# A change to a kernel

A Trainium2 kernel in raw Bass. Each change is traced through the code before it is run; then its result is given, and at the end why.

## The inputs

From the reference program:

~~~python
kernel_name = 'mk_adaln_d2_jaxref_r8_d89cf4'
~~~

The reference program's inputs, by name, type and shape:

~~~text
L0_attn_x: float32 [8, 256, 128]
L0_attn_wq1: float32 [16, 128, 8]
L0_attn_wk1: float32 [16, 128, 8]
L0_attn_wq2: float32 [16, 128, 8]
L0_attn_wk2: float32 [16, 128, 8]
L0_attn_wv: float32 [16, 128, 8]
L0_attn_ln_gamma: float32 [128]
L0_attn_ln_beta: float32 [128]
L0_attn_lamb: float32 []
L0_ffn_wg: float32 [128, 16]
L0_ffn_bg: float32 [16]
L0_ffn_w1: float32 [16, 128, 32]
L0_ffn_b1: float32 [16, 32]
L0_ffn_w2: float32 [16, 32, 128]
L0_ffn_b2: float32 [16, 128]
L0_ffn_gamma: float32 [128]
L0_ffn_beta: float32 [128]
L0_c: float32 [8, 128]
L0_wmod: float32 [128, 768]
L1_attn_Wq: float32 [128, 128]
L1_attn_Wk: float32 [128, 128]
L1_attn_Wv: float32 [128, 128]
L1_attn_Wo: float32 [128, 128]
L1_attn_W_down_kv: float32 [128, 32]
L1_attn_W_up_k: float32 [32, 128]
L1_attn_W_up_v: float32 [32, 128]
L1_ffn_router_w: float32 [128, 8]
L1_ffn_router_b: float32 [8]
L1_ffn_sw1: float32 [128, 256]
L1_ffn_sb1: float32 [256]
L1_ffn_sw2: float32 [256, 128]
L1_ffn_sb2: float32 [128]
L1_ffn_rw1: float32 [8, 128, 256]
L1_ffn_rb1: float32 [8, 256]
L1_ffn_rw2: float32 [8, 256, 128]
L1_ffn_rb2: float32 [8, 128]
L1_c: float32 [8, 128]
L1_wmod: float32 [128, 768]
~~~

## The kernel

This version passes the check below. Parts that the changes do not touch are left out, as marked.

~~~python
import concourse.bass as bass
from concourse import mybir
from contextlib import ExitStack
F32 = mybir.dt.float32
F32R = mybir.dt.float32r
BF16 = mybir.dt.bfloat16
ALU = mybir.AluOpType
ACT = mybir.ActivationFunctionType
AX = mybir.AxisListType
B, T, C, H, HS = 8, 256, 128, 16, 8
NT = T // 128
G, J = 4, 4
E0, F0 = 16, 32
E1, F1 = 8, 256
NF0 = E0 * F0 // 128
NF1 = F1 // 128 + E1 * F1 // 128
# ... lines 17 to 33 left out
EARLY_AT, N_EARLY = spans(EARLY)
LATE_AT, N_LATE = spans(LATE)
ROWS_AT, N_ROWS = spans(ROWS)
def ds(i, n=1):
    return bass.ds(i, n)
def build(nc, x, early, late, rows, b2, wup, rb2, out):
    ctx = ExitStack()
    with ctx:
        scope = [ctx]
        def sb(name, shape, dt=F32):
            return scope[0].enter_context(nc.sbuf_tensor(name, shape, dt))
# ... lines 45 to 50 left out
        banks = [ctx.enter_context(nc.psum_tensor(f"bank{i}", [128, 512], F32)) for i in range(8)]
        ps_a, ps_b, ps_pv, ps_m = banks[0:2], banks[2:4], banks[4:6], banks[6:8]
# ... lines 53 to 55 left out
        def we(name, a=0, n=None):
            lo, hi = EARLY_AT[name]
            return w_early[:, lo + a:hi if n is None else lo + a + n]
        def wl(name, a=0, n=None):
            lo, hi = LATE_AT[name]
            return w_late[:, lo + a:hi if n is None else lo + a + n]
        def wr(name):
            lo, hi = ROWS_AT[name]
            return w_rows[0:1, lo:hi]
        ident = we("ident")
        ones = sb("ones", [128, 512])
        zeros = sb("zeros", [8, 512])
        x_all = sb("x_all", [128, B * NT, C])
        h2t = sb("h2t", [128, B * T])
        silu = sb("silu", [128, 2 * B])
        silu_t = sb("silu_t", [128, 2 * B])
        mod_c = sb("mod_c", [128, 8, B])
# ... lines 73 to 103 left out
        wrec = sb("wrec", [128, 2 * C])
# ... lines 105 to 138 left out
        s_st = [sem(f"stack_loaded{g}") for g in range(G)]
        s_mrow = [sem(f"max_rows_loaded{g}") for g in range(G)]
# ... lines 141 to 183 left out
        s_g = sem("hidden_done")
        s_ge = sem("gelu_done")
        s_gs = sem("routing_gpsimd")
        s_mask = sem("mask_done")
        s_hm = sem("hidden_masked")
        s_z = sem("z_done")
        s_zst, s_zmv, s_zeps, s_zrs, s_zn = (sem(f"z_{n}") for n in ("stats", "meanvar", "eps", "rstd", "normal"))
# ... lines 191 to 196 stand in the diff
        xn3 = sb("xn3", [128, NT, C])
# ... lines 198 to 209 stand in the diff
        o1 = sb("o1", [128, NT, C])
        o1t = sb("o1t", [128, T])
        yg = sb("yg", [128, NT, C])
        c_w = sem("weights_folded")
        c_wp = sem("weights_products")
        c_s, c_clip, c_mul, c_max = sem("scores1"), sem("clipped"), sem("decayed"), sem("max1")
        c_exp, c_pt, c_ev = sem("exp1"), sem("exp_turned"), sem("exp_turned_copied")
        c_pv = sem("pv1")
        c_ot, c_otr, c_ok = sem("pv1_copied"), sem("pv1_turned"), sem("pv1_turned_copied")
        c_ln = [[sem(f"ln1_{i}_{n}") for n in ("stats", "meanvar", "eps", "rstd", "normal")] for i in range(2)]
        c_xt, c_ht = sem("x1_turned"), sem("h1_ready")
        c_qk, c_qhi, c_khi, c_lo = sem("qk1"), sem("q1_high"), sem("k1_high"), sem("qk1_low")
        c_v, c_vs, c_vc = sem("v1"), sem("v1_staged"), sem("v1_spread")
        c_st = [sem(f"stack1_loaded{g}") for g in range(G)]
        c_rc, c_o, c_oT, c_ots = sem("inverse1"), sem("o1_ready"), sem("o1_turned"), sem("o1_turned_copied")
# ... lines 225 to 230 stand in the diff
        eq1 = sb("eq1", [128, B * NT, E1])
        pick1 = sb("pick1", [128, B * NT, E1])
        cols1 = [sb(f"cols1_{i}", [128, B * NT]) for i in range(2)]
# ... lines 234 to 240 stand in the diff
        f_h, f_ge = sem("hidden1"), sem("gelu1")
        f_wc = sem("weights_batch")
        f_se = sem("second_layer")
        f_acc = sem("sum_steps")
        f_out = sem("out_written")
# ... lines 246 to 253 stand in the diff
            [("oT1", -1, s_ok, 4, 1), ("oT2", -1, s_ok, 4, 2), ("h2T", -2, s_h2, 1, 0), ("oT3", -1, s_ok, 4, 3),
             ("k", 1, s_klo, 1, 0), ("oT0", 0, s_ok, 4, 0)]]
        def wait_emptied(pe, bank, name, b, orders=ORDER_M):
            order = orders[bank]
            at = [u[0] for u in order].index(name)
            for back in range(1, 2 * len(order)):
                k, it = (at - back) % len(order), b + (at - back) // len(order)
                _, off, s, per, which = order[k]
                if isinstance(it, int) and not 0 <= it + off < B:
                    continue
                pe.wait_ge(s, per * (it + off) + which + 1)
                return
        def has(b, off):
            return not isinstance(b, int) or 0 <= b + off < B
        def run_loop(eng, body, aside=lambda: None, past=1, first=lambda: None, last=lambda: None):
            body(-1)
            first()
            body(0)
            aside()
            for b in range(1, 1 + past):
                body(b)
            with eng.Fori(1 + past, B - 1) as b:
                body(b)
            for b in range(B - 1, B + past):
                if b == B + past - 1:
                    last()
                body(b)
        def over_pairs(eng, body):
            with eng.Fori(0, B // 2 - 1) as pair:
                for i in range(2):
                    body(2 * pair + i, i)
            body(B - 2, 0)
            body(B - 1, 1, last=True)
        def ge(eng, s, value, least=1):
            if not isinstance(value, int) or value >= least:
                eng.wait_ge(s, value)
# ... lines 290 to 302 left out
        def _(sp):
            sp.dma_start(w_early[:, :], early).then_inc(s_in, 16)
            sp.dma_start(x_all[:, :, :], x).then_inc(s_xin, 16)
            sp.dma_start(w_rows[:, :], rows).then_inc(s_rows, 16)
            sp.dma_start(w_late[:, :], late).then_inc(s_late, 16)
            for b in range(B):
                sp.dma_start(b2t[E0 * b:E0 * b + E0, :], b2).then_inc(s_b2, 16)
            sp.dma_start(wup_s[:, :], wup).then_inc(s_small, 16)
            sp.dma_start(rb2_s[:, :], rb2).then_inc(s_small, 16)
            sp.wait_ge(s_const, 4)
            for g in range(G):
                sp.dma_start(stack[3::16, g, 1, :, :].bitcast(F32),
                             ones[0:8, :].rearrange("p (w t) -> p w t", w=2)).then_inc(s_st[g], 16)
            def load_stack(b, g):
                if g == 0:
                    sp.wait_ge(s_klo, b + 1)
                    sp.wait_ge(s_qlo, b + 1)
                ge(sp, s_b_full, 32 * b - 24 + 8 * g)
                rows_g = slice(32 * g, 32 * g + 32)
                for part, src in ((0, hl[rows_g, 2:0:-1]), (1, hl[rows_g, 2:4]), (2, hl[rows_g, 0:2])):
                    sp.dma_start(stack[part::4, g, :, :, :].bitcast(F32), src.bitcast(F32)).then_inc(s_st[g], 16)
                sp.dma_start(stack[3::16, g, 0, :, :].bitcast(F32),
                             zeros[:, :].rearrange("p (w t) -> p w t", w=2)).then_inc(s_st[g], 16)
            def load_max(b, g):
                sp.wait_ge(s_mcp, 4 * b + g + 1)
                sp.dma_start(stack[3::16, g, 0, :, :].bitcast(F32),
# ... lines 329 to 343 left out
            run_loop(sp, body, past=2)
            def load_stack1(b, g):
                if g == 0:
                    sp.wait_ge(c_lo, b + 1)
                ge(sp, c_s, 16 * b - 12 + 4 * g)
                rows_g = slice(32 * g, 32 * g + 32)
                for part, src in ((0, hl1[rows_g, 2:0:-1]), (1, hl1[rows_g, 2:4]), (2, hl1[rows_g, 0:2]),
                                  (3, hl1[rows_g, 0:4:3])):
                    sp.dma_start(stack1[part::4, g, :, :].bitcast(F32), src.bitcast(F32)).then_inc(c_st[g], 16)
            def body1(b):
                if has(b, 0):
                    load_stack1(b, 3)
# ... lines 356 to 362 stand in the diff
            sp.wait_ge(f_out, 16 * B)
        @block.gpsimd
        def _(gp):
            gp.memset(zeros[:, :], 0.0).then_inc(s_const, 1)
            gp.memset(ones[:, :], 1.0).then_inc(s_const, 1)
            gp.memset(half[:, :], -0.5).then_inc(s_setg, 1)
# ... lines 369 to 391 left out
            def body(b):
# ... lines 393 to 400 left out
                if has(b, -1):
# ... lines 402 to 404 left out
                    gp.tensor_tensor(prod[:, :, :, :, :].rearrange("p g w t (j d) -> p (g w t j) d", d=HS),
                                     ok[:, :, :, :, :, 0:HS].rearrange("p g w t j d -> p (g w t j) d"),
                                     rs[:, :, :, :].rearrange("p g w x -> p (g w x)").unsqueeze(2).broadcast_to(
                                         [128, G * 2 * NT * J, HS]), ALU.mult).then_inc(s_pr, 1)
                    gp.wait_ge(s_pr, c + 1)
                    ge(gp, s_ln[1][4], c)
                    gp.tensor_tensor(o_t[:, :, :].rearrange("p t (g x) -> p g t x", g=G), prod[:, :, 0, :, :],
# ... lines 412 to 428 left out
            def rows_in():
# ... lines 430 to 435 left out
                for b in range(B):
                    ins = gp.tensor_scalar(b2m[:, b, :], b2t[:, :], wl("blocks", b, 1), None, ALU.mult)
                ins.then_inc(s_gs, 1)
            gp.wait_ge(s_xin, 16)
            run_loop(gp, body, rows_in, past=2, first=rows_out)
            def turn_back(b, i):
                gp.tensor_copy(h2c[:, i, :], h2t[:, ds(T * b, T)]).then_inc(s_h2c, 1)
            def experts0(b, i, last=False):
                if not last:
# ... lines 445 to 450 left out
                gp.tensor_tensor(zg[:, i, :, :], zn[:, i, :, :], tabs[:, ds(b), 2, :].broadcast_to([128, NT, C]),
                                 ALU.mult).then_inc(s_zg, 1)
                gp.wait_ge(s_zg, b + 1)
                gp.tensor_tensor(zb[:, i, :, :], zg[:, i, :, :], tabs[:, ds(b), 3, :].broadcast_to([128, NT, C]),
                                 ALU.add).then_inc(s_zb, 1)
                gp.wait_ge(s_zb, b + 1)
                gp.tensor_tensor(x_all[:, ds(NT * b, NT), :], x_all[:, ds(NT * b, NT), :], zb[:, i, :, :],
# ... lines 458 to 461 left out
            def inverse_std1(i, b):
                gp.wait_ge(c_ln[i][1], b + 1)
                gp.tensor_tensor(rstd1[i][:, :], meanvar1[i][:, :, 1], eps_c[:, :], ALU.add).then_inc(c_ln[i][2], 1)
                gp.wait_ge(c_ln[i][2], b + 1)
                gp.tensor_tensor(rstd1[i][:, :], rstd1[i][:, :], half[:, :], ALU.pow).then_inc(c_ln[i][3], 1)
            def spread_v1(b, part):
                gp.wait_ge(c_vs, b + 1)
# ... lines 469 to 472 left out
            def body1(b):
                for u in range(H):
                    if has(b, 0):
                        n = 16 * b + u
                        gp.wait_ge(c_clip, n + 1)
                        ge(gp, c_exp, n - 3)
                        gp.tensor_tensor(dec[:, u % 4, :], clip[:, u % 2, :], wl("decay"), ALU.mult).then_inc(c_mul, 1)
                    if u == 0 and has(b, 1):
                        inverse_std1(0, b + 1)
                    if u == 4 and has(b, 0):
# ... lines 483 to 489 stand in the diff
                        for p in range(2):
                            for w in range(2):
                                g = 2 * p + w
                                ins = gp.tensor_tensor(
                                    o1[:, :, 32 * g:32 * g + 32].rearrange("p t (j d) -> p t j d", d=HS),
# ... lines 495 to 509 stand in the diff
            with gp.Fori(1, B // 2) as pair:
                for i in range(2):
                    b = 2 * pair + i
                    gp.wait_ge(f_se, NT * (b - 1))
                    hold(gp)
                    gp.tensor_copy(w9c[:, i, :], w9t[:, ds(T * b, T)]).then_inc(f_wc, 1)
        @block.scalar
        def _(act):
            act.wait_ge(s_in, 16)
            nc.scalar.activation(silu_t[:, :], we("ct"), ACT.Exp, scale=-1.0).then_inc(s_seta, 1)
            def exp_fill(b, r, j):
# ... lines 521 to 524 left out
                nc.scalar.activation(probs[:, r % 2, j, :], ps_b[j % 2][:, :], ACT.Exp,
                                     scale=SCALE0).then_inc(s_exp, 1)
            def copy_pv(b, g):
                act.wait_ge(s_pv, 8 * b + 2 * g + 2)
                ge(act, s_otr, 4 * b + g - 1)
                nc.scalar.activation(ot[:, g % 2, :], ps_pv[g % 2][:, :], ACT.Copy).then_inc(s_ot, 1)
            def copy_turned(b, g):
# ... lines 532 to 534 left out
                src = ps_m[1][:, :].rearrange("p (x j e) -> p x j e", j=J, e=32)[:, :, :, 0:HS + 1]
                nc.scalar.activation(ok[:, g, :, :, :, :].rearrange("p w t j d -> p (w t) j d"), src,
                                     ACT.Copy).then_inc(s_ok, 1)
            def copy_max(b, g):
                act.wait_ge(s_mtr, 4 * b + g + 1)
                ge(act, s_mrow[g], 16 * b)
                nc.scalar.activation(mrow[:, g, :], ps_m[0][0:8, :], ACT.Copy).then_inc(s_mcp, 1)
            def body(b):
                for u in range(8):
                    bb, off, r = b_round(b, u)
                    pb, poff, pr = pv_round(b, u)
                    for j in range(2):
                        if has(b, off):
# ... lines 548 to 552 left out
                    for j in range(2, 4):
                        if has(b, off):
# ... lines 555 to 559 left out
                    if u == 4 and has(b, -2):
                        act.wait_ge(s_h2p, b - 1)
                        nc.scalar.activation(h2t[:, ds(T * (b - 2), T)], ps_m[1][:, 0:T], ACT.Identity,
                                             scale=mod_c[:, 3, ds(b - 2)], bias=mod_c[:, 2, ds(b - 2)]).then_inc(s_h2, 1)
                    if u == 3 and has(b, 1):
                        act.wait_ge(s_xt, b + 2)
                        ge(act, s_v, b + 1)
                        nc.scalar.activation(ht[:, :], ps_m[0][:, 0:T], ACT.Identity, scale=mod_c[:, 1, ds(b + 1)],
                                             bias=mod_c[:, 0, ds(b + 1)]).then_inc(s_ht, 1)
                    if u == 5 and has(b, 1):
                        act.wait_ge(s_q, b + 2)
                        for g in range(G):
                            ge(act, s_st[g], 64 * (b + 1) + 16, 17)
                        nc.scalar.activation(hl[:, 2, :, :].rearrange("p w t -> p (w t)"), ps_m[0][:, :],
                                             ACT.Copy).then_inc(s_qhi, 1)
                        act.wait_ge(s_k, b + 2)
                        nc.scalar.activation(hl[:, 1, :, :].rearrange("p w t -> p (w t)"), ps_m[1][:, :],
                                             ACT.Copy).then_inc(s_khi, 1)
                    if u == 6 and has(b, 1):
                        act.wait_ge(s_v, b + 2)
                        ge(act, s_vc, 2 * b + 2)
                        nc.scalar.activation(vs[:, :, :, :].rearrange("p t h d -> p (t h d)"), ps_m[0][:, 0:T],
                                             ACT.Copy).then_inc(s_vs, 1)
            def gelu(n):
                f, c = n % NF0, n // NF0
                act.wait_ge(s_g, n + 1)
                nc.scalar.activation(h1[:, f, c * 512:(c + 1) * 512], ps_b[n % 2][:, :], ACT.Gelu,
                                     bias=wl("b1", f, 1)).then_inc(s_ge, 1)
            def before_last():
                act.wait_ge(c_wp, 1)
                nc.scalar.activation(wlat[:, :], ps_a[1][0:32, 0:C], ACT.Copy).then_inc(c_w, 1)
# ... lines 591 to 594 left out
                nc.scalar.activation(wrec[:, :], ps_a[1][:, C:3 * C], ACT.Copy).then_inc(c_w, 1)
                for n in range(6, 12):
                    gelu(n)
            def spreading():
                nc.scalar.activation(spread[:, :].rearrange("p (r f) -> p r f", f=F0),
                                     ident.unsqueeze(2).broadcast_to([128, 128, F0]), ACT.Copy).then_inc(s_gs, 1)
            run_loop(act, body, past=2, first=spreading, last=before_last)
            act.wait_ge(s_r, 2)
            nc.scalar.activation(lg[:, :, :], lg[:, :, :], ACT.Exp).then_inc(s_rexp, 1)
# ... lines 604 to 606 left out
            nc.scalar.activation(route[:, :], ps_a[1][:, 0:T], ACT.Copy).then_inc(s_rtc, 1)
            def body1(b):
                for u in range(H):
                    h, off = at(u, 3)
                    if has(b, off):
                        n = 16 * (b + off) + h
                        act.wait_ge(c_max, n + 1)
                        ge(act, c_pt, n - 1)
                        for t in range(NT):
                            ins = nc.scalar.activation(prob1[:, h % 2, t * T:(t + 1) * T], dec[:, h % 4, t * T:(t + 1) * T],
                                                       ACT.Exp, bias=negmax1[:, h % 4, t:t + 1])
                        ins.then_inc(c_exp, 1)
                    h, off = at(u, 4)
                    if has(b, off):
                        n = 16 * (b + off) + h
                        act.wait_ge(c_pt, n + 1)
                        if h % 4 == 0:
# ... lines 624 to 649 stand in the diff
                        nc.scalar.activation(hl1[:, 2, :], ps_m[1][:, 0:T], ACT.Copy).then_inc(c_qhi, 1)
                        nc.scalar.activation(hl1[:, 1, :], ps_m[1][:, T:2 * T], ACT.Copy).then_inc(c_khi, 1)
                    if u == 7 and has(b, 1):
                        act.wait_ge(c_v, b + 2)
# ... lines 654 to 674 stand in the diff
                for k in range(2):
                    f = 2 * f2 + k
# ... lines 677 to 683 stand in the diff
        @block.vector
        def _(dve):
            steps = [0]
            def link(ins):
                steps[0] += 1
                ins.then_inc(s_set, 1)
                dve.wait_ge(s_set, steps[0])
# ... lines 691 to 697 left out
            mods = ps_m[0][:, 0:8 * B].rearrange("p (k b) -> p k b", b=B)
            link(nc.vector.tensor_copy(mod_c[:, 0::2, :], mods[:, 0::2, :]))
            link(nc.vector.tensor_scalar(mod_c[:, 1::2, :], mods[:, 1::2, :], 1.0, None, ALU.add))
            def gates():
                dve.wait_ge(s_setp, 2)
                flat = lambda t: t[:, :, :].rearrange("p a c -> p (a c)")
                link(nc.vector.tensor_copy(flat(gate8), ps_a[0][0:8, :]))
# ... lines 705 to 712 left out
                link(nc.vector.tensor_copy(lam_c[:, 0:1], ps_b[0][:, 0:1]))
                link(nc.vector.tensor_scalar(lam_c[:, 1:2], lam_c[:, 0:1], -1.0, 1.0, ALU.mult, ALU.add))
                link(nc.vector.tensor_copy(flat(gam8), ps_a[1][0:8, :]))
# ... lines 716 to 731 left out
            def take_max(b, u, j):
                n = 32 * b + 4 * u + j
                dve.wait_ge(s_a_full, n + 1)
                nc.vector.tensor_reduce(negmax[:, u // 2, u % 2, :, j],
                                        ps_a[j % 2][:, :].rearrange("p (t k) -> p t k", t=NT), AX.X, ALU.max,
# ... lines 737 to 800 left out
            def fold():
                dve.wait_ge(s_late, 16)
                nc.vector.tensor_tensor(wkv[:, :], wl("wkt"), wl("wvt"), ALU.add).then_inc(c_w, 1)
# ... lines 804 to 858 left out
            def experts0(b, i, last=False):
                dve.wait_ge(s_z, b + 1)
                for t in range(NT):
                    ins = nc.vector.bn_stats(zst[:, i, t, :], ps_pv[i][:, t * C:(t + 1) * C])
# ... lines 863 to 868 left out
                if not last:
                    mask_hidden(b + 1, 1 - i)
                dve.wait_ge(s_zrs, b + 1)
                for t in range(NT):
                    ins = nc.vector.tensor_scalar(zn[:, i, t, :], ps_pv[i][:, t * C:(t + 1) * C],
# ... lines 874 to 879 left out
            def ln_stats1(i, b):
                for t in range(NT):
                    ins = nc.vector.bn_stats(stats1[i][:, t, :],
                                             x_all[:, ds(NT * b + t), :].rearrange("p a c -> p (a c)"))
                ins.then_inc(c_ln[i][0], 1)
                dve.wait_ge(c_ln[i][0], b + 1)
# ... lines 886 to 888 left out
                ins.then_inc(c_ln[i][1], 1)
            def normalise1(i, b, dst):
                dve.wait_ge(c_ln[i][3], b + 1)
                for t in range(NT):
                    ins = nc.vector.tensor_scalar(dst[:, t, :].unsqueeze(1), x_all[:, ds(NT * b + t), :],
                                                  meanvar1[i][:, t, 0:1], rstd1[i][:, t:t + 1], ALU.subtract, ALU.mult)
                ins.then_inc(c_ln[i][4], 1)
            def body1(b):
                for u in range(H):
                    if has(b, 0):
# ... lines 899 to 901 left out
                        nc.vector.tensor_scalar(clip[:, u % 2, :], ps_a[u % 2][:, :], -CLAMP / SCALE1, CLAMP / SCALE1,
                                                ALU.max, ALU.min).then_inc(c_clip, 1)
                    h, off = at(u, 2)
                    if has(b, off):
                        n = 16 * (b + off) + h
                        dve.wait_ge(c_mul, n + 1)
                        ge(dve, c_exp, n - 3)
                        nc.vector.tensor_reduce(negmax1[:, h % 4, :], dec[:, h % 4, :].rearrange("p (t k) -> p t k", t=NT),
                                                AX.X, ALU.max, negate=True).then_inc(c_max, 1)
                    if u == 0 and has(b, 1):
                        ge(dve, c_ln[0][4], b + 1)
                        ln_stats1(0, b + 1)
# ... lines 914 to 920 stand in the diff
                                             ok1[:, :, :, :, :, HS].rearrange("p a w t j -> p (a w t j)")
                                             ).then_inc(c_rc, 1)
                    if u == 6 and has(b, 1):
                        dve.wait_ge(c_khi, b + 2)
                        for lo, hi, part in ((0, 2, 0), (3, 1, 1)):
# ... lines 926 to 946 stand in the diff
                ins.then_inc(f_r, 1)
# ... lines 948 to 954 stand in the diff
            dve.wait_ge(f_exp, 1)
            step1(nc.vector.tensor_reduce(cols1[0][:, :], lg1[:, :, :], AX.X, ALU.add))
            step1(nc.vector.reciprocal(cols1[0][:, :], cols1[0][:, :]))
            step1(nc.vector.tensor_tensor(lg1[:, :, :], lg1[:, :, :], over1(cols1[0]), ALU.mult))
            for k in range(2):
                src = [lg1, sc1][k]
# ... lines 961 to 965 left out
                if k == 0:
                    step1(nc.vector.scalar_tensor_tensor(flat2(sc1), flat2(pick1), -4.0, flat2(lg1), ALU.mult, ALU.add))
            step1(nc.vector.tensor_tensor(flat2(pick1), flat2(pick1), flat2(eq1), ALU.add))
            step1(nc.vector.tensor_tensor(w9[:, :, 0:E1], pick1[:, :, :], lg1[:, :, :], ALU.mult))
            step1(nc.vector.memset(w9[:, :, E1:E1 + 1], 1.0))
# ... lines 971 to 973 left out
            def token_tile(c, i, t):
                base = ACC_STEPS * (NT * (c + 1) + t)
                k = [0]
                w = lambda e: w9[:, ds(NT * c + t), e]
# ... lines 978 to 984 left out
                expert = lambda e: [[ps_a[0], ps_a[1]], [ps_m[0], ps_m[1]]][t][e // 4][:, e % 4 * C:(e % 4 + 1) * C]
                link1(nc.vector.tensor_scalar(acc[:, t, 0, :], expert(0), w(0), None, ALU.mult))
                for e in range(1, E1):
# ... lines 988 to 991 left out
                link1(nc.vector.tensor_tensor(acc[:, t, 0, :], acc[:, t, 1, :], ps_pv[t][:, 0:C], ALU.add))
                then()
                link1(nc.vector.tensor_tensor(tile(acc[:, t, 1, :]), tile(acc[:, t, 0, :]), tabs[:, ds(c), 5, :], ALU.mult))
                then()
                link1(nc.vector.tensor_tensor(x_all[:, ds(NT * c + t), :], tile(acc[:, t, 1, :]), x_all[:, ds(NT * c + t), :],
                                              ALU.add))
                assert k[0] == ACC_STEPS
            with dve.Fori(0, B // 2) as pair:
                for i in range(2):
                    for t in range(NT):
                        token_tile(2 * pair + i, i, t)
        @block.tensor
        def _(pe):
            mm = nc.tensor.matmul
            pe.wait_ge(s_in, 16)
            pe.wait_ge(s_set, 3)
            for l in range(2):
                for i, chunk in enumerate((0, 1, 3, 4)):
# ... lines 1010 to 1021 left out
            mm(ps_a[1][0:8, :], ones[0:1, 0:8], wr("gammas"), start=True, stop=True).then_inc(s_setp, 1)
            mm(ps_b[0][:, 0:1], ones[0:1, 0:128], wr("lamb"), start=True, stop=True).then_inc(s_setp, 1)
# ... lines 1024 to 1062 left out
            def turn_pv(b, g, it):
                wait_emptied(pe, 1, f"oT{g}", it)
# ... lines 1065 to 1069 left out
            def turn(bank, src, s):
                for t in range(NT):
                    ins = nc.tensor.transpose(ps_m[bank][:, t * 128:(t + 1) * 128], src[:, t, :], ident)
                ins.then_inc(s, 1)
# ... lines 1074 to 1078 left out
            def body(b):
                for u in range(8):
                    bb, off, r = b_round(b, u)
# ... lines 1082 to 1101 left out
                    if u == 3 and has(b, 1):
                        wait_emptied(pe, 0, "xT", b)
# ... lines 1104 to 1139 left out
            def before_last():
# ... lines 1141 to 1143 left out
                mm(ps_a[1][0:32, 0:C], wl("wdown"), wkv[:, :], start=True, stop=True).then_inc(c_wp, 1)
# ... lines 1145 to 1147 left out
                mm(ps_a[1][:, C:3 * C], wlat[:, :], wup_s[:, :], start=True, stop=True).then_inc(c_wp, 1)
# ... lines 1149 to 1166 left out
            def mask(b, i):
                for f in range(NF0):
                    ins = mm([ps_a, ps_b][i][f // 2][:, f % 2 * T:(f % 2 + 1) * T],
                             spread[:, ds((E0 * b + 4 * f) * F0, 128)], selb[:, :], start=True, stop=True)
                ins.then_inc(s_mask, 1)
            def experts0(b, i, last=False):
                if not last:
# ... lines 1174 to 1177 left out
                for t in range(NT):
                    o = ps_pv[i][:, t * C:(t + 1) * C]
                    for f in range(NF0):
                        mm(o, hm[:, i, f, t * 128:(t + 1) * 128], wl("w2", f * C, C), start=(f == 0), stop=False)
                    mm(o, sel[:, t * 128:(t + 1) * 128], b2m[:, ds(b), :].rearrange("p a c -> p (a c)"),
                       start=False, stop=False)
                    ins = mm(o, h2c[:, i, t * 128:(t + 1) * 128], ident, start=False, stop=True)
# ... lines 1185 to 1188 left out
            def scores1(b, h):
# ... lines 1190 to 1192 left out
                ge(pe, c_clip, n - 1)
                rows_j = slice(32 * j, 32 * j + 32)
                for t in range(NT):
                    ins = mm(ps_a[h % 2][:, t * T:(t + 1) * T], stack1[rows_j, g, 0, t * 128:(t + 1) * 128],
                             stack1[rows_j, g, 1, :], start=True, stop=True)
                ins.then_inc(c_s, 1)
            def turn_exp(b, h):
                n = 16 * b + h
                pe.wait_ge(c_exp, n + 1)
                ge(pe, c_ev, n - 1)
                for k in range(NT):
                    for t in range(NT):
                        ins = nc.tensor.transpose(ps_b[h % 2][:, k * T + t * 128:k * T + (t + 1) * 128],
                                                  prob1[:, h % 2, t * T + k * 128:t * T + (k + 1) * 128], ident)
                ins.then_inc(c_pt, 1)
            def pv1(b, r):
                pe.wait_ge(c_ev, 16 * b + 4 * r + 4)
# ... lines 1210 to 1212 left out
                for k in range(NT):
                    for j in range(J):
                        ins = mm(ps_pv[r // 2][32 * j:32 * j + 32, r % 2 * T:(r % 2 + 1) * T], v32[:, k, J * r + j, :],
                                 probt[:, r % 2, j, k * T:(k + 1) * T], start=(k == 0), stop=(k == NT - 1))
                ins.then_inc(c_pv, 1)
            def body1(b):
                for u in range(H):
                    if has(b, 0):
                        scores1(b, u)
                    h, off = at(u, 4)
                    if has(b, off):
                        turn_exp(b + off, h)
# ... lines 1225 to 1231 stand in the diff
                            for k in range(2 * NT):
# ... lines 1233 to 1276 stand in the diff
                if i >= 2:
                    pe.wait_ge(f_wtc, i - 1)
# ... lines 1279 to 1292 stand in the diff
                pe.wait_ge(f_acc, ACC_STEPS * (NT * c + t + 1))
                shared = ps_pv[t][:, 0:C]
                mm(shared, w9c[:, i, t * 128:(t + 1) * 128], rb2_s[:, :], start=True, stop=False)
                for f in range(NF1):
                    lhs = hid[:, i, f, t * 128:(t + 1) * 128]
                    e = (f - 2) // 2
# ... lines 1299 to 1313 stand in the diff
            chunk(B - 1, 1, last=True)
def layout(i):
    import numpy as np
    f = {k: np.asarray(v) for k, v in i.items()}
    heads = lambda w: w.transpose(1, 0, 2).reshape(C, H * HS)
    tiles = lambda w, n: w.reshape(n, 128, -1).transpose(1, 0, 2).reshape(128, -1)
# ... lines 1320 to 1326 left out
    l = {"wg": f["L0_ffn_wg"], "w1": f["L0_ffn_w1"].transpose(1, 0, 2).reshape(C, E0 * F0),
# ... lines 1328 to 1330 left out
         "wq": f["L1_attn_Wq"], "wkt": f["L1_attn_Wk"].T, "wvt": f["L1_attn_Wv"].T, "wo": f["L1_attn_Wo"],
         "wdown": f["L1_attn_W_down_kv"], "router": f["L1_ffn_router_w"],
         "w1b": np.concatenate([f["L1_ffn_sw1"], f["L1_ffn_rw1"].transpose(1, 0, 2).reshape(C, E1 * F1)], 1),
         "b1b": np.concatenate([f["L1_ffn_sb1"], f["L1_ffn_rb1"].reshape(-1)]).reshape(NF1, 128).T,
         "w2b": np.concatenate([tiles(f["L1_ffn_sw2"], 2), tiles(f["L1_ffn_rw2"].reshape(E1 * F1, C), NF1 - 2)], 1),
         "decay": tiles(decay, NT)}
    r = {"gammas": np.concatenate([f[f"L0_{n}"] for n in ("attn_ln_gamma", "attn_ln_beta", "ffn_gamma", "ffn_beta")]),
         "lamb": f["L0_attn_lamb"].reshape(1), "bg": f["L0_ffn_bg"], "rb": f["L1_ffn_router_b"]}
# ... lines 1339 to 1356 left out
~~~

## The check

Each version is built for the chip and then run in the instruction-level simulator with its race detector on. The run must end, and the outputs must be finite and agree with the reference within bounds. A version can fail by a data race, a semaphore race, a deadlock, NaN or inf, wrong values, a read of memory that it has not written, or a refusal by the build. The simulator fills memory that was never written with NaN and refuses most reads of bytes that still belong to an earlier tile.

## Change 1, to the kernel above

~~~diff
--- before.py
+++ after.py
@@ -191,6 +191,11 @@
         s_h2c = sem("h2_copied")
         s_zg, s_zb, s_zx = sem("z_gamma"), sem("z_beta"), sem("z_added")
         new_scope()
+        stack1 = sb("stack1", [128, G, 2, T], F32R)
+        clip = sb("clip", [128, 2, NT * T])
+        dec = sb("dec", [128, 4, NT * T])
+        prob1 = sb("prob1", [128, 2, NT * T])
+        probt = sb("probt", [128, 2, J, NT * T])
         stats1 = [sb(f"stats1_{i}", [128, NT, 6]) for i in range(2)]
         meanvar1 = [sb(f"meanvar1_{i}", [128, NT, 2]) for i in range(2)]
         rstd1 = [sb(f"rstd1_{i}", [128, NT]) for i in range(2)]
@@ -198,12 +203,7 @@
         xn4 = sb("xn4", [128, NT, C])
         ht1 = sb("ht1", [128, T])
         hl1 = sb("hl1", [128, 4, T], F32R)
-        stack1 = sb("stack1", [128, G, 2, T], F32R)
-        clip = sb("clip", [128, 2, NT * T])
-        dec = sb("dec", [128, 4, NT * T])
         negmax1 = sb("negmax1", [128, 4, NT])
-        prob1 = sb("prob1", [128, 2, NT * T])
-        probt = sb("probt", [128, 2, J, NT * T])
         ot1 = sb("ot1", [128, 2, 2 * T])
         ok1 = sb("ok1", [128, 2, 2, NT, J, HS + 1])
         rs1 = sb("rs1", [128, 2, 2, NT, J])
@@ -225,6 +225,7 @@
         c_y, c_yg, c_x = sem("y"), sem("y_gated"), sem("x3_ready")
         c_h4p, c_h4 = sem("h4_turned"), sem("h4_ready")
         new_scope()
+        hid = sb("hid", [128, 2, NF1, T])
         lg1 = sb("lg1", [128, B * NT, E1])
         sc1 = sb("sc1", [128, B * NT, E1])
         key1 = sb("key1", [128, B * NT, E1])
@@ -234,7 +235,6 @@
         w9 = sb("w9", [128, B * NT, E1 + 1])
         w9t = sb("w9t", [E1 + 1, B * T])
         w9c = sb("w9c", [E1 + 1, 2, T])
-        hid = sb("hid", [128, 2, NF1, T])
         acc = sb("acc", [128, 2, 2, C])
         f_lg, f_r, f_exp = sem("logits1"), sem("routing1_vector"), sem("routing1_exp")
         f_wt, f_wtc = sem("weights_turned"), sem("weights_turned_copied")
@@ -246,8 +246,8 @@
         def at(u, lag):
             return (u - lag, 0) if u >= lag else (u - lag + H, -1)
         ORDER_1 = [
-            [("xT", 1, c_ht, 1, 0), ("v", 1, c_vs, 1, 0), ("oT", -1, c_ots, 1, 0), ("h4T", -1, c_h4, 1, 0)],
-            [("t1", -1, c_ok, 2, 1), ("qk", 1, c_lo, 1, 0), ("y", -1, c_yg, 1, 0), ("t0", 0, c_ok, 2, 0)]]
+            [("h4T", -2, c_h4, 1, 0), ("xT", 1, c_ht, 1, 0), ("v", 1, c_vs, 1, 0), ("oT", -1, c_ots, 1, 0)],
+            [("qk", 1, c_lo, 1, 0), ("t1", -1, c_ok, 2, 1), ("y", -1, c_yg, 1, 0), ("t0", 0, c_ok, 2, 0)]]
         ORDER_M = [
             [("mT3", -1, s_mcp, 4, 3), ("mT0", 0, s_mcp, 4, 0), ("xT", 1, s_ht, 1, 0), ("mT1", 0, s_mcp, 4, 1),
              ("q", 1, s_qlo, 1, 0), ("mT2", 0, s_mcp, 4, 2), ("v", 1, s_vs, 1, 0)],
@@ -356,7 +356,7 @@
                 if has(b, 1):
                     for g in range(3):
                         load_stack1(b + 1, g)
-            run_loop(sp, body1)
+            run_loop(sp, body1, past=2)
             with sp.Fori(0, B) as b:
                 sp.wait_ge(f_acc, ACC_STEPS * NT * (b + 2))
                 sp.dma_start(out[:, ds(NT * b, NT), :], x_all[:, ds(NT * b, NT), :]).then_inc(f_out, 16)
@@ -483,7 +483,7 @@
                         spread_v1(b, 0)
                     if u == 5 and has(b, 0):
                         spread_v1(b, 1)
-                    if u == 6 and has(b, -1):
+                    if u == 9 and has(b, -1):
                         c = b - 1
                         gp.wait_ge(c_rc, c + 1)
                         ge(gp, c_oT, c)
@@ -495,15 +495,15 @@
                                     ok1[:, p, w, :, :, 0:HS],
                                     rs1[:, p, w, :, :].unsqueeze(3).broadcast_to([128, NT, J, HS]), ALU.mult)
                         ins.then_inc(c_o, 1)
-                    if u == 10 and has(b, -1):
+                    if u == 14 and has(b, -1):
                         c = b - 1
                         gp.wait_ge(c_yg, c + 1)
                         gp.tensor_tensor(x_all[:, ds(NT * c, NT), :], x_all[:, ds(NT * c, NT), :], yg[:, :, :],
                                          ALU.add).then_inc(c_x, 1)
-                    if u == 11 and has(b, -1):
+                    if u == 15 and has(b, -1):
                         inverse_std1(1, b - 1)
             gp.wait_ge(s_zx, B)
-            run_loop(gp, body1)
+            run_loop(gp, body1, past=2)
             gp.wait_ge(f_wtc, 4)
             for i in range(2):
                 gp.tensor_copy(w9c[:, i, :], w9t[:, T * i:T * (i + 1)]).then_inc(f_wc, 1)
@@ -624,26 +624,31 @@
                             ge(act, c_pv, 4 * (b + off) + h // 4 - 1)
                         nc.scalar.activation(probt[:, h // 4 % 2, h % 4, :], ps_b[h % 2][:, :],
                                              ACT.Copy).then_inc(c_ev, 1)
-                    for p, tick, off in ((0, 12, 0), (1, 4, -1)):
+                    for p, tick, off in ((0, 13, 0), (1, 5, -1)):
                         if u == tick and has(b, off):
                             c = b + off
                             act.wait_ge(c_pv, 4 * c + 2 * p + 2)
                             ge(act, c_otr, 2 * c + p - 1)
                             nc.scalar.activation(ot1[:, p, :], ps_pv[p][:, :], ACT.Copy).then_inc(c_ot, 1)
-                        if u == tick + 1 and has(b, off):
-                            c = b + off
+                    for p, tick in ((0, 0), (1, 8)):
+                        if u == tick and has(b, -1):
+                            c = b - 1
                             act.wait_ge(c_otr, 2 * c + p + 1)
                             if p == 0:
                                 ge(act, c_o, c)
                             src = ps_m[1][:, :].rearrange("p (x j e) -> p x j e", j=J, e=32)[:, :, :, 0:HS + 1]
                             nc.scalar.activation(ok1[:, p, :, :, :, :].rearrange("p w t j d -> p (w t) j d"), src,
                                                  ACT.Copy).then_inc(c_ok, 1)
+                    if u == 2 and has(b, -2):
+                        act.wait_ge(c_h4p, b - 1)
+                        nc.scalar.activation(h2t[:, ds(T * (b - 2), T)], ps_m[0][:, 0:T], ACT.Identity,
+                                             scale=mod_c[:, 7, ds(b - 2)], bias=mod_c[:, 6, ds(b - 2)]).then_inc(c_h4, 1)
                     if u == 3 and has(b, 1):
                         act.wait_ge(c_xt, b + 2)
                         ge(act, c_v, b + 1)
                         nc.scalar.activation(ht1[:, :], ps_m[0][:, 0:T], ACT.Identity, scale=mod_c[:, 5, ds(b + 1)],
                                              bias=mod_c[:, 4, ds(b + 1)]).then_inc(c_ht, 1)
-                    if u == 6 and has(b, 1):
+                    if u == 5 and has(b, 1):
                         act.wait_ge(c_qk, b + 2)
                         for g in range(G):
                             ge(act, c_st[g], 64 * (b + 1))
@@ -654,21 +659,10 @@
                         ge(act, c_vc, 2 * b + 2)
                         nc.scalar.activation(vs[:, :, :, :].rearrange("p t h d -> p (t h d)"), ps_m[0][:, 0:T],
                                              ACT.Copy).then_inc(c_vs, 1)
-                    if u == 8 and has(b, -1):
+                    if u == 12 and has(b, -1):
                         act.wait_ge(c_oT, b)
                         ge(act, c_y, b - 1)
                         nc.scalar.activation(o1t[:, :], ps_m[0][:, 0:T], ACT.Copy).then_inc(c_ots, 1)
-                    if u == 15 and has(b, -1):
-                        act.wait_ge(c_h4p, b)
-                        nc.scalar.activation(h2t[:, ds(T * (b - 1), T)], ps_m[0][:, 0:T], ACT.Identity,
-                                             scale=mod_c[:, 7, ds(b - 1)], bias=mod_c[:, 6, ds(b - 1)]).then_inc(c_h4, 1)
-            run_loop(act, body1)
-            act.wait_ge(f_r, 2)
-            nc.scalar.activation(lg1[:, :, :], lg1[:, :, :], ACT.Exp).then_inc(f_exp, 1)
-            for i in range(4):
-                act.wait_ge(f_wt, i + 1)
-                nc.scalar.activation(w9t[:, 512 * i:512 * (i + 1)], ps_pv[i % 2][0:E1 + 1, :],
-                                     ACT.Copy).then_inc(f_wtc, 1)
             def gelus(c, i, f2):
                 n = 9 * c + f2
                 act.wait_ge(f_h, n + 1)
@@ -677,7 +671,19 @@
                     ins = nc.scalar.activation(hid[:, i, f, :], ps_b[(i + f2) % 2][:, k * T:(k + 1) * T], ACT.Gelu,
                                                bias=wl("b1b", f, 1))
                 ins.then_inc(f_ge, 1)
-            with act.Fori(0, B // 2) as pair:
+            def before_last1():
+                for f2 in range(NF1 // 2):
+                    gelus(0, 0, f2)
+            run_loop(act, body1, past=2, last=before_last1)
+            act.wait_ge(f_r, 2)
+            nc.scalar.activation(lg1[:, :, :], lg1[:, :, :], ACT.Exp).then_inc(f_exp, 1)
+            for i in range(4):
+                act.wait_ge(f_wt, i + 1)
+                nc.scalar.activation(w9t[:, 512 * i:512 * (i + 1)], ps_pv[i % 2][0:E1 + 1, :],
+                                     ACT.Copy).then_inc(f_wtc, 1)
+            for f2 in range(NF1 // 2):
+                gelus(1, 1, f2)
+            with act.Fori(1, B // 2) as pair:
                 for i in range(2):
                     for f2 in range(NF1 // 2):
                         gelus(2 * pair + i, i, f2)
@@ -914,7 +920,7 @@
                     if u == 1 and has(b, 1):
                         ge(dve, c_xt, b + 1)
                         normalise1(0, b + 1, xn3)
-                    if u == 5 and has(b, -1):
+                    if u == 9 and has(b, -1):
                         dve.wait_ge(c_ok, 2 * b)
                         ge(dve, c_o, b - 1)
                         nc.vector.reciprocal(rs1[:, :, :, :, :].rearrange("p a w t j -> p (a w t j)"),
@@ -926,21 +932,21 @@
                             ins = nc.vector.tensor_tensor(hl1[:, lo, :], ps_m[1][:, part * T:(part + 1) * T],
                                                           hl1[:, hi, :].bitcast(F32), ALU.subtract)
                         ins.then_inc(c_lo, 1)
-                    if u == 9 and has(b, -1):
+                    if u == 14 and has(b, -1):
                         dve.wait_ge(c_y, b)
                         ge(dve, c_x, b - 1)
                         nc.vector.tensor_tensor(yg[:, :, :], ps_m[1][:, 0:T].rearrange("p (t c) -> p t c", t=NT),
                                                 tabs[:, ds(b - 1), 4, :].broadcast_to([128, NT, C]),
                                                 ALU.mult).then_inc(c_yg, 1)
-                    if u == 11 and has(b, -1):
+                    if u == 15 and has(b, -1):
                         dve.wait_ge(c_x, b)
                         ge(dve, c_ln[1][4], b - 1)
                         ln_stats1(1, b - 1)
-                    if u == 12 and has(b, -1):
-                        ge(dve, c_h4p, b - 1)
-                        normalise1(1, b - 1, xn4)
+                    if u == 0 and has(b, -2):
+                        ge(dve, c_h4p, b - 2)
+                        normalise1(1, b - 2, xn4)
             dve.wait_ge(s_zx, B)
-            run_loop(dve, body1)
+            run_loop(dve, body1, past=2)
             steps[0] = 0
             def step1(ins):
                 steps[0] += 1
@@ -948,7 +954,7 @@
                 dve.wait_ge(f_r, steps[0])
             over1 = lambda t: t[:, :].unsqueeze(2).broadcast_to([128, B * NT, E1])
             iota1 = wl("iota", 0, E1).unsqueeze(1).broadcast_to([128, B * NT, E1])
-            dve.wait_ge(f_lg, 1)
+            dve.wait_ge(f_lg, 2)
             logits = ps_a[0][:, 0:B * NT * E1].rearrange("p (a e) -> p a e", e=E1)
             step1(nc.vector.tensor_reduce(cols1[0][:, :], logits, AX.X, ALU.max))
             step1(nc.vector.tensor_tensor(lg1[:, :, :], logits, over1(cols1[0]), ALU.subtract))
@@ -1225,7 +1231,37 @@
                     for r, tick, off in ((0, 8, 0), (1, 12, 0), (2, 0, -1), (3, 4, -1)):
                         if u == tick and has(b, off):
                             pv1(b + off, r)
-                    for p, tick, off in ((0, 13, 0), (1, 5, -1)):
+                    if u == 1 and has(b, -2):
+                        wait_emptied(pe, 0, "h4T", b, ORDER_1)
+                        pe.wait_ge(c_ln[1][4], b - 1)
+                        turn(0, xn4, c_h4p)
+                    if u == 2 and has(b, 1):
+                        wait_emptied(pe, 0, "xT", b, ORDER_1)
+                        pe.wait_ge(c_ln[0][4], b + 2)
+                        turn(0, xn3, c_xt)
+                    if u == 4 and has(b, 1):
+                        wait_emptied(pe, 1, "qk", b, ORDER_1)
+                        pe.wait_ge(c_ht, b + 2)
+                        mm(ps_m[1][:, 0:T], wl("wq"), ht1[:, :], start=True, stop=True)
+                        mm(ps_m[1][:, T:2 * T], wrec[:, 0:C], ht1[:, :], start=True, stop=True).then_inc(c_qk, 1)
+                    if u == 5 and has(b, 1):
+                        wait_emptied(pe, 0, "v", b, ORDER_1)
+                        for t in range(NT):
+                            ins = mm(ps_m[0][:, t * C:(t + 1) * C], ht1[:, t * 128:(t + 1) * 128], wrec[:, C:2 * C],
+                                     start=True, stop=True)
+                        ins.then_inc(c_v, 1)
+                    if u == 11 and has(b, -1):
+                        wait_emptied(pe, 0, "oT", b, ORDER_1)
+                        pe.wait_ge(c_o, b)
+                        turn(0, o1, c_oT)
+                    if u == 13 and has(b, -1):
+                        wait_emptied(pe, 1, "y", b, ORDER_1)
+                        pe.wait_ge(c_ots, b)
+                        for t in range(NT):
+                            ins = mm(ps_m[1][:, t * C:(t + 1) * C], o1t[:, t * 128:(t + 1) * 128], wl("wo"),
+                                     start=True, stop=True)
+                        ins.then_inc(c_y, 1)
+                    for p, tick, off in ((0, 15, 0), (1, 7, -1)):
                         if u == tick and has(b, off):
                             wait_emptied(pe, 1, f"t{p}", b, ORDER_1)
                             pe.wait_ge(c_ot, 2 * (b + off) + p + 1)
@@ -1233,44 +1269,30 @@
                                 ins = nc.tensor.transpose(ps_m[1][:, k * 128:(k + 1) * 128],
                                                           ot1[:, p, k * 128:(k + 1) * 128], ident)
                             ins.then_inc(c_otr, 1)
-                    if u == 3 and has(b, 1):
-                        wait_emptied(pe, 0, "xT", b, ORDER_1)
-                        pe.wait_ge(c_ln[0][4], b + 2)
-                        turn(0, xn3, c_xt)
-                    if u == 6 and has(b, 1):
-                        wait_emptied(pe, 1, "qk", b, ORDER_1)
-                        pe.wait_ge(c_ht, b + 2)
-                        mm(ps_m[1][:, 0:T], wl("wq"), ht1[:, :], start=True, stop=True)
-                        mm(ps_m[1][:, T:2 * T], wrec[:, 0:C], ht1[:, :], start=True, stop=True).then_inc(c_qk, 1)
-                    if u == 7 and has(b, 1):
-                        wait_emptied(pe, 0, "v", b, ORDER_1)
-                        for t in range(NT):
-                            ins = mm(ps_m[0][:, t * C:(t + 1) * C], ht1[:, t * 128:(t + 1) * 128], wrec[:, C:2 * C],
-                                     start=True, stop=True)
-                        ins.then_inc(c_v, 1)
-                    if u == 8 and has(b, -1):
-                        wait_emptied(pe, 0, "oT", b, ORDER_1)
-                        pe.wait_ge(c_o, b)
-                        turn(0, o1, c_oT)
-                    if u == 9 and has(b, -1):
-                        wait_emptied(pe, 1, "y", b, ORDER_1)
-                        pe.wait_ge(c_ots, b)
-                        for t in range(NT):
-                            ins = mm(ps_m[1][:, t * C:(t + 1) * C], o1t[:, t * 128:(t + 1) * 128], wl("wo"),
-                                     start=True, stop=True)
-                        ins.then_inc(c_y, 1)
-                    if u == 14 and has(b, -1):
-                        wait_emptied(pe, 0, "h4T", b, ORDER_1)
-                        pe.wait_ge(c_ln[1][4], b)
-                        turn(0, xn4, c_h4p)
-            run_loop(pe, body1)
+            def hidden1(c, i, f2):
+                ge(pe, f_ge, 9 * c + f2 - 1)
+                for k in range(2):
+                    ins = mm(ps_b[(i + f2) % 2][:, k * T:(k + 1) * T], wl("w1b", (2 * f2 + k) * 128, 128),
+                             h2t[:, ds(T * c, T)], start=True, stop=True)
+                ins.then_inc(f_h, 1)
+            def logits1(lo, hi):
+                for t in range(lo, hi):
+                    o = ps_a[0][:, t * E1:(t + 1) * E1]
+                    mm(o, ones[0:1, 0:128], wr("rb"), start=True, stop=False)
+                    ins = mm(o, h2t[:, t * 128:(t + 1) * 128], wl("router"), start=False, stop=True)
+                ins.then_inc(f_lg, 1)
+            def before_last1():
+                pe.wait_ge(c_ev, 16 * B)
+                pe.wait_ge(c_clip, 16 * B)
+                pe.wait_ge(c_h4, B - 1)
+                for f2 in range(NF1 // 2):
+                    hidden1(0, 0, f2)
+                logits1(0, NT * (B - 1))
+            run_loop(pe, body1, past=2, last=before_last1)
             pe.wait_ge(c_h4, B)
-            pe.wait_ge(c_clip, 16 * B)
-            for t in range(B * NT):
-                o = ps_a[0][:, t * E1:(t + 1) * E1]
-                mm(o, ones[0:1, 0:128], wr("rb"), start=True, stop=False)
-                ins = mm(o, h2t[:, t * 128:(t + 1) * 128], wl("router"), start=False, stop=True)
-            ins.then_inc(f_lg, 1)
+            logits1(NT * (B - 1), NT * B)
+            for f2 in range(NF1 // 2):
+                hidden1(1, 1, f2)
             pe.wait_ge(f_r, W9_STEPS)
             pe.wait_ge(c_ot, 2 * B)
             for i in range(4):
@@ -1279,14 +1301,7 @@
                 for k in range(4):
                     ins = nc.tensor.transpose(ps_pv[i % 2][0:E1 + 1, k * 128:(k + 1) * 128], w9[:, 4 * i + k, :], ident)
                 ins.then_inc(f_wt, 1)
-            pe.wait_ge(c_ev, 16 * B)
             pe.wait_ge(f_wtc, 4)
-            def hidden1(c, i, f2):
-                ge(pe, f_ge, 9 * c + f2 - 1)
-                for k in range(2):
-                    ins = mm(ps_b[(i + f2) % 2][:, k * T:(k + 1) * T], wl("w1b", (2 * f2 + k) * 128, 128),
-                             h2t[:, ds(T * c, T)], start=True, stop=True)
-                ins.then_inc(f_h, 1)
             def second(c, i, t):
                 pe.wait_ge(f_ge, 9 * c + 9)
                 pe.wait_ge(f_wc, c + 1)
@@ -1299,15 +1314,15 @@
                     o = shared if f < 2 else [ps_a, ps_m][t][e // 4][:, e % 4 * C:(e % 4 + 1) * C]
                     ins = mm(o, lhs, wl("w2b", f * C, C), start=(f % 2 == 0 and f >= 2), stop=(f % 2 == 1))
                 ins.then_inc(f_se, 1)
-            for f2 in range(NF1 // 2):
-                hidden1(0, 0, f2)
-            def chunk(c, i, last=False):
+            def chunk(c, i, last=False, ahead=True):
                 for f2 in range(NF1 // 2):
-                    if not last:
+                    if not last and ahead:
                         hidden1(c + 1, 1 - i, f2)
                     if f2 in (1, 5):
                         second(c, i, f2 // 4)
-            with pe.Fori(0, B // 2 - 1) as pair:
+            chunk(0, 0, ahead=False)
+            chunk(1, 1)
+            with pe.Fori(1, B // 2 - 1) as pair:
                 for i in range(2):
                     chunk(2 * pair + i, i)
             chunk(B - 2, 0)
~~~

### Trace

1. The diff, in order.
- Allocation, first scope: `stack1`, `clip`, `dec`, `prob1`, `probt` move to the front of the layer-1 scope. Next scope: `hid` moves to the front.
- `ORDER_1`: bank `ps_m[0]` becomes h4T(-2), xT, v, oT. Bank `ps_m[1]` becomes qk, t1, y, t0.
- SP, GpSimd: `past=2`. GpSimd inverse product moves to tick 9, residual to 14, `inverse_std1(1)` to 15.
- ScalarE: `ot1` copies at 13/5, `ok1` copies at 0/8, h4 at tick 2 with offset -2, q/k at 5, `o1t` at 12. `before_last1` adds `gelus(0, 0, ...)`; `gelus(1, 1, ...)` follows the `w9t` copies; the loop starts at 1.
- VectorE: reciprocal 9, `yg` 14, stats 15, normalise at tick 0 with offset -2, `f_lg` wait is 2.
- TensorE: new ticks, `before_last1` with `hidden1(0, 0, ...)` and most logits, then the last logits and `hidden1(1, 1, ...)` before the `w9` transposes. `chunk(0, 0, ahead=False)` and `chunk(1, 1)` are peeled.

2. `run_loop` with past=2, B=8: bodies -1, 0, 1, 2, the loop over 3..6, then 7, 8, `last()`, 9. In body(9), `has(9, -1)` asks for batch 8 and is false; `has(9, -2)` is batch 7 and true. Only normalise, h4T and the h4 activation run there. All five engines agree on past=2.

3. Does `ORDER_1` match TensorE's issue? Bank 0: ticks 1, 2, 5, 11 issue h4T, xT, v, oT. Bank 1: ticks 4, 7, 13, 15 issue qk, t1, y, t0. For b=4, qk looks back to t0 of batch 3 and waits for `c_ok` 2*3+1=7. ScalarE raises it to 7 at tick 0 of b=4 (c=3, p=0). t1 waits for `c_lo` 6, y for `c_ok` 8 (tick 8), t0 for `c_yg` 4 (tick 14). xT waits for `c_h4` 3, which is batch 2, written at tick 2. Each value names the last reader of the bank.

4. Is there a cycle inside a trip? The tail for c=b-1 runs: ScalarE 8 `c_ok` 2b, VectorE 9 `c_rc`, GpSimd 9 `c_o`, TensorE 11 `c_oT`, ScalarE 12 `c_ots`, TensorE 13 `c_y`, VectorE 14 `c_yg`, GpSimd 14 `c_x`, VectorE 15 stats, GpSimd 15 inverse. The next trip has VectorE 0, TensorE 1, ScalarE 2. Each engine's ticks ascend, and within tick 15 VectorE's statistics do not wait for GpSimd's later inverse. No cycle.

5. Can the buffers be overwritten early? `xn4` waits for `c_h4p` b-2, the count after batch b-3 was turned. `meanvar1[1]` for b-1 waits for `c_ln[1][4]` b-1, so b-2 is normalised. `ot1[:, p]` waits for `c_otr` 2c+p-1, its previous transpose. `ok1` is refilled after `c_o` c. Rewriting `hl1` at tick 5 needs `c_st[g]` 64(b+1); SP issues group 3 of batch b at the start of its body(b) once `c_s` is 16b. These close.

6. Which bytes does the earlier `hid` cover? NF1 = 2 + 16 = 18, so each `hid[:, i]` is 18*256*4 = 18432 bytes, 36864 in all. In front of the earlier scope stand `stack1` 8192, `clip` 4096, `dec` 8192, `prob1` 4096 and `probt` 16384, 40960 in all. The lines of `new_scope` are left out; if it reuses the scope's space from its start, half 0 covers `stack1`, `clip` and part of `dec`.
TensorE waits for `c_ev` 128 and `c_clip` 128 before `hidden1(0, 0, 0)`. `c_ev` 128 follows `c_pt`, `c_exp`, `c_max` and `c_mul` for the last head, so the GpSimd read of `clip`, the VectorE and ScalarE reads of `dec` and the score matmuls are done before `f_h` lets ScalarE write. Half 1 reaches into `probt`, whose last reader `pv1` (r=3, b=8, tick 4) precedes the `hidden1` matmuls on TensorE. The Trainium skill's tensor engine page says matmuls start and complete in program order, so `f_h` covers those reads.

7. The early part, numerically. `pe.wait_ge(c_h4, B - 1)` needs 7; ScalarE's body(8) at tick 2 converts batch 6, giving 7, before its `last()`. `hidden1(0, 0, f2)` waits for `f_ge` f2-1: 1 at f2=2, up to 7 at f2=8. ScalarE's `before_last1` runs `gelus(0, 0, 0..8)` at the same place, and `f_ge` ends at 9. The bank is `(0 + f2) % 2` on both sides. This pair runs through.

8. Logits: tiles 0..13 read batches 0..6 of `h2t`, covered by `c_h4` 7. Body(9) then turns batch 7, ScalarE raises `c_h4` to 8, and tiles 14, 15 follow. Each start/accumulate pair is contiguous, so clearing the bank's bits with the next start does not disturb a finished group. `f_lg` reaches 2, and VectorE waits for 2.

9. Next, TensorE's following block:
`for f2 in range(NF1 // 2): hidden1(1, 1, f2)`, with `ge(pe, f_ge, 9 * c + f2 - 1)` and c=1.
- f2=0: wait for 8; `f_ge` is 9, passes.
- f2=1: wait for 9, passes.
- f2=2: wait for 10. `ge` skips only integers below 1, so this is a real wait.
Who supplies the tenth increment? `f_ge` is raised by `ins.then_inc(f_ge, 1)` in `gelus`, once per call, and calls 1..9 were batch 0. The tenth is `gelus(1, 1, 0)`.

10. Where does ScalarE stand then? After body(9) it issues `act.wait_ge(f_r, 2)`, the Exp, then
`for i in range(4): act.wait_ge(f_wt, i + 1)`
and the `w9t` copies; only then `for f2 in range(NF1 // 2): gelus(1, 1, f2)`. `f_r` 2 comes from VectorE's first routing steps once `f_lg` is 2, so ScalarE reaches `act.wait_ge(f_wt, 1)`.
`f_wt` is incremented by the TensorE transposes of `w9`, `ins.then_inc(f_wt, 1)`, which stand after the whole `hidden1(1, 1, ...)` loop and after `pe.wait_ge(f_r, W9_STEPS)`. TensorE is held at f2=2, before them.

11. Could anything reorder out of it? The wait for `f_ge` >= 10 sits on TensorE's own stream, ahead of the transposes; ScalarE's queue is strict FIFO, so the gelu cannot pass the `f_wt` wait. The skill's reorder window pulls only weight loads ahead, not these transposes. TensorE waits for ScalarE's tenth gelu, ScalarE waits for TensorE's first weight transpose, and neither depends on timing. VectorE finishes its routing, then waits for `f_se`-like progress in partly omitted lines; GpSimd stops at `gp.wait_ge(f_wtc, 4)`, and SP at `f_acc`. None of them raises `f_ge` or `f_wt`.

12. The remaining hunks: `chunk(0, 0, ahead=False)` omits issuing batch 1 again, and `chunk(1, 1)` issues batch 2 ahead, so the `9 * c + f2` numbering would fit if reached. ScalarE's loop from pair 1 starts at batch 2 and also fits. They are never reached.

13. Weighing: the moved memory, the bank order and the extra trip close with their waits in steps 3 to 8. The one fault is the crossed order of steps 9 to 11, met on every schedule: `f_ge` stays at 9 against a wait for 10 while `f_wt` stays at 0 against a wait for 1. The forecast is a deadlock.

Verdict before the run: it deadlocks (chance of passing: 2 in 100).

### Result

The version deadlocked.

~~~text
DeadlockException: Deadlock detected!
simulate(): machine quiescent with 54 timeline(s) still parked — deadlock:
  core 0 I-1175: parked on SemWait { wait: SyncWait { sync_type: semaphore, id: 236, ant_name: Some("weights_turned_copied"), wait_mode: sem_ge_imm, wait_value: Some(4), wait_reg: None }, receive_overhead_ns: 35 }
  core 0 I-2787: parked on SemWait { wait: SyncWait { sync_type: semaphore, id: 235, ant_name: Some("weights_turned"), wait_mode: sem_ge_imm, wait_value: Some(1), wait_reg: None }, receive_overhead_ns: 8 }
[cut]
~~~

## Trying a fix

Steps 9 to 11 found it: the parked `weights_turned` wait for 1 is ScalarE's `f_wt` wait, and `weights_turned_copied` for 4 is GpSimd's; the `f_ge` wait is cut. `gelus(1, 1, f2)` must precede the `w9t` copies, which keeps TensorE's early second hidden batch.

~~~diff
--- before.py
+++ after.py
@@ -678,10 +678,10 @@
             act.wait_ge(f_r, 2)
             nc.scalar.activation(lg1[:, :, :], lg1[:, :, :], ACT.Exp).then_inc(f_exp, 1)
+            for f2 in range(NF1 // 2):
+                gelus(1, 1, f2)
             for i in range(4):
                 act.wait_ge(f_wt, i + 1)
                 nc.scalar.activation(w9t[:, 512 * i:512 * (i + 1)], ps_pv[i % 2][0:E1 + 1, :],
                                      ACT.Copy).then_inc(f_wtc, 1)
-            for f2 in range(NF1 // 2):
-                gelus(1, 1, f2)
             with act.Fori(1, B // 2) as pair:
                 for i in range(2):
~~~

ScalarE now answers each `f_h` from 10 to 18 before it needs `f_wt`, so TensorE reaches the transposes. The Exp stays first, so VectorE finishes its routing. No count or space total changes. Half 1 of `hid` is now written before the routing ends, but `lg1` to `acc` lie behind it, and the old readers of its bytes precede `f_h`. The risk left is a race that the deadlock hid, among the moved buffers or in left-out lines. Chance of passing: 88 in 100.

The patched version passed the check.

The run confirms that nine `gelus(1, 1, f2)` calls ahead of the `f_wt` waits let the kernel end with right values; the patched version was not run on a chip. The patch cures the fault and adds no wait. It gives up only the early place of the `w9t` copies, which now stand behind those calls on ScalarE. Moving TensorE's `hidden1(1, 1, f2)` loop behind the `w9` transposes would also break the cycle, but would lose that early start.

## Why change 1 failed

The deciding rule comes from the code: two in-order streams hang when each waits for an increment that stands behind the other's wait. In the kernel before the change no `hidden1` of batch 1 stood before the `w9` transposes, so the cycle was absent. A chip would hang too (not run). The Trainium skill's page on debugging hangs names unsatisfiable semaphore waits as a usual cause.

The trace in hindsight. Steps 9 and 10 decided it, and both hold on a recount. Step 6 rested on the left-out lines of `new_scope`, and step 11 on partly left-out VectorE lines, but neither carries the verdict. TensorE's wait is not in the printed message and follows from the code. The patched version keeps the moved buffers, the new `ORDER_1` and `past=2` and passes, which supports steps 3 to 8 for the simulator only.

To carry over. When one engine's work for a later batch is hoisted ahead of a setup phase that it shares with the engine that consumes that work, lay out both streams' waits and increments side by side, and check that a double-buffered producer's third step does not need a consumer placed behind that setup phase.
